# Start-up of the raw-Bass graph-attention layernorm kernel: PE warm-up matmuls on a zeroed tile and a new split of the first loads between the SP and ACT queues

A Trainium2 kernel in raw Bass, reviewed for correctness before it was run.

## The reference

~~~python
import numpy as np
import jax
import jax.numpy as jnp
def _softmax(x, axis=-1):
    return jax.nn.softmax(x, axis=axis)
def _gelu(x):
    return jax.nn.gelu(x, approximate=True)
def _silu(x):
    return jax.nn.silu(x)
def _sigmoid(x):
    return jax.nn.sigmoid(x)
def _layernorm(x, axis=-1, eps=1e-05):
    m = jnp.mean(x, axis=axis, keepdims=True)
    v = jnp.var(x, axis=axis, keepdims=True)
    return (x - m) / jnp.sqrt(v + eps)
def _scatter_add(tgt, idx, src, axis=0):
    return tgt.at[idx].add(src)
def _segment_sum(src, seg, n):
    return jax.ops.segment_sum(src, seg, n)
kernel_name = 'mk_adj_resnorm_d1_adj_r2_537992'
def setup_inputs(seed: int=0):
    np.random.seed(seed)
    _w = jnp.asarray
    def _rec_inputs():
        import jax
        import jax.numpy as jnp
        _gk = jax.random.key(seed)
        x = -0.0002422 + 1 * jax.random.normal(jax.random.fold_in(_gk, 1), (128, 128, 512), jnp.float32)
        _a = jax.random.bernoulli(jax.random.fold_in(_gk, 2), 0.125, (128, 128, 128))
        adj = _a.astype(jnp.int32)
        return (x, adj)
    x, adj = _rec_inputs()
    def _L0_gnn_setup():
        import jax, jax.numpy as jnp
        import numpy as np
        IN_DIM = 512
        OUT_DIM = 512
        BATCH = 128
        NUM_OBJS = 100
        key = jax.random.key(seed)
        k1, k2, k3, k4, k5 = jax.random.split(key, 5)
        stdv = 1.0 / np.sqrt(OUT_DIM)
        feature = jax.random.normal(k1, (BATCH, NUM_OBJS, IN_DIM), dtype=jnp.float32)
        graph = jax.random.randint(k2, (BATCH, NUM_OBJS, NUM_OBJS), 0, 2, dtype=jnp.int32)
        weight = jax.random.uniform(k3, (IN_DIM, OUT_DIM), dtype=jnp.float32, minval=-stdv, maxval=stdv)
        wq = jax.random.uniform(k4, (IN_DIM, OUT_DIM), dtype=jnp.float32, minval=-stdv, maxval=stdv)
        wk = jax.random.uniform(k5, (IN_DIM, OUT_DIM), dtype=jnp.float32, minval=-stdv, maxval=stdv)
        return {'feature': feature, 'graph': graph, 'weight': weight, 'wq': wq, 'wk': wk}
    _L0_gnn_all = _L0_gnn_setup()
    _L0_gnn_in = {k: v for k, v in _L0_gnn_all.items() if k in ('weight', 'wq', 'wk')}
    del _L0_gnn_all
    return {'x': x, 'adj': adj, 'L0_gnn_weight': _L0_gnn_in['weight'], 'L0_gnn_wq': _L0_gnn_in['wq'], 'L0_gnn_wk': _L0_gnn_in['wk']}
def reference(x, adj, L0_gnn_weight, L0_gnn_wq, L0_gnn_wk):
    import jax
    import jax.numpy as jnp
    def _L0_gnn_ref(feature, graph, weight, wq, wk):
        import jax, jax.numpy as jnp
        import numpy as np
        IN_DIM = 512
        OUT_DIM = 512
        BATCH = 128
        NUM_OBJS = 100
        output = jnp.einsum('bni,io->bno', feature, weight)
        q = jnp.einsum('bni,io->bno', feature, wq)
        k = jnp.einsum('bni,io->bno', feature, wk)
        alpha = jnp.einsum('bno,bmo->bnm', q, k)
        alpha = jnp.maximum(alpha, 0.0) * (graph != 0).astype(alpha.dtype)
        alpha = jax.nn.softmax(alpha, axis=1)
        return jnp.einsum('bnm,bmo->bno', alpha, output)
    x = _layernorm(x + _L0_gnn_ref(x, adj, L0_gnn_weight, L0_gnn_wq, L0_gnn_wk), axis=-1)
    return x
_drawn_inputs = setup_inputs
def setup_inputs(seed=0):
    import zlib
    import numpy as np
    out = dict(_drawn_inputs(seed))
    spreads = {}
    factors = {}
    for name, (base, spread) in spreads.items():
        noise = np.random.default_rng([zlib.crc32(name.encode()), seed]).standard_normal(out[name].shape)
        drawn = base * np.exp(spread * noise) if base else spread * noise
        out[name] = jnp.asarray(drawn.astype(out[name].dtype))
    for name, factor in factors.items():
        out[name] = (out[name] * factor).astype(out[name].dtype)
    return out
~~~

## The kernel before

This version passed the check below.

~~~python
from contextlib import ExitStack
import concourse.bass as bass
from concourse import mybir
F32 = mybir.dt.float32
F32R = mybir.dt.float32r
I32 = mybir.dt.int32
ALU = mybir.AluOpType
ACT = mybir.ActivationFunctionType
AX_X = mybir.AxisListType.X
P = 128
G = 4
BANK = 512
EPS = 1e-5
def graph_attention_layernorm(nc, xt, x, adjt, w, wqt, wkt, out):
    groups, _, chunks, cols = xt.shape
    nodes = x.shape[1]
    d = x.shape[2]
    assert nodes == P and chunks * P == d == BANK and cols == G * nodes and G == chunks == 4
    assert groups % 2 == 0 and groups >= 6
    last_group = groups - 1
    half = (d + nodes) // 2
    w_tail = half - nodes
    v_from = BANK - half
    alpha_from = v_from + d
    x_g = x.rearrange("(g b) n d -> g n b d", b=G)
    out_g = out.rearrange("(g b) n d -> g n b d", b=G)
    ctx = ExitStack()
    with ctx:
        def sb(name, shape, dt=F32):
            return ctx.enter_context(nc.sbuf_tensor(name, shape, dt))
        def sem(name):
            return ctx.enter_context(nc.semaphore(name))
        w_raw = sb("w_raw", [P, chunks, d])
        wqt_raw = sb("wqt_raw", [P, chunks, d])
        wkt_raw = sb("wkt_raw", [P, chunks, d])
        m_hi = sb("m_hi", [P, chunks, d], F32R)
        m_lo = sb("m_lo", [P, chunks, d], F32R)
        w_hi = sb("w_hi", [P, chunks, half], F32R)
        w_lo = sb("w_lo", [P, chunks, half], F32R)
        wy_hi = sb("wy_hi", [P, chunks, G, half], F32R)
        wy_lo = sb("wy_lo", [P, chunks, G, half], F32R)
        xt_in = [sb(f"xt_in{s}", [P, chunks, cols]) for s in range(2)]
        xt_hi = [sb(f"xt_hi{s}", [P, chunks, cols], F32R) for s in range(2)]
        xt_lo = [sb(f"xt_lo{s}", [P, chunks, cols], F32R) for s in range(2)]
        x_in = [sb(f"x_in{s}", [P, G, d]) for s in range(2)]
        adj_in = [sb(f"adj_in{s}", [P, cols], I32) for s in range(2)]
        result = x_in
        v_hi = sb("v_hi", [P, G, d], F32R)
        v_lo = sb("v_lo", [P, G, d], F32R)
        masked = sb("masked", [P, cols])
        shifted = sb("shifted", [P, cols])
        expd = sb("expd", [P, cols])
        prob = sb("prob", [P, cols])
        p_hi = sb("p_hi", [P, cols], F32R)
        p_lo = sb("p_lo", [P, cols], F32R)
        row_max = sb("row_max", [P, G])
        row_sum = sb("row_sum", [P, G])
        row_inv = sb("row_inv", [P, G])
        stats = sb("stats", [P, G, 6])
        mean_gap, mean_sum, square_sum = sb("mean_gap", [P, G]), sb("mean_sum", [P, G]), sb("square_sum", [P, G])
        gap_term, square_term = sb("gap_term", [P, G]), sb("square_term", [P, G])
        minus_mean = sb("minus_mean", [P, G])
        var_eps = sb("var_eps", [P, G])
        minus_half = sb("minus_half", [P, G])
        rstd = sb("rstd", [P, G])
        offset = sb("offset", [P, G])
        ignored = sb("ignored", [P, G])
        wq_hi, wq_lo, wk_hi, wk_lo = v_hi, v_lo, xt_hi[1], xt_lo[1]
        pair = [ctx.enter_context(nc.psum_tensor(f"pair{i}", [P, 2 * BANK], F32)) for i in range(4)]
        bank = [pair[i // 2][:, (i % 2) * BANK:(i % 2 + 1) * BANK] for i in range(8)]
        v_of = [pair[b][:, v_from:alpha_from] for b in range(G)]
        alpha_of = [pair[b][:, alpha_from:alpha_from + nodes] for b in range(G)]
        def attended(g_is_last, b):
            return bank[b if g_is_last else 4 + b]
        wqk_loaded = [sem(f"wqk_loaded{o}") for o in range(chunks)]
        w_loaded = sem("w_loaded")
        xt_loaded = [sem(f"xt_loaded{s}") for s in range(2)]
        x_loaded = [sem(f"x_loaded{s}") for s in range(2)]
        adj_loaded = [sem(f"adj_loaded{s}") for s in range(2)]
        stored = [sem(f"stored{s}") for s in range(2)]
        m_done = sem("m_done")
        yt_done = sem("yt_done")
        v_done = sem("v_done")
        v_head_done = sem("v_head_done")
        attn_done = sem("attn_done")
        wqk_hi_done = sem("wqk_hi_done")
        m_hi_done, w_hi_done = sem("m_hi_done"), sem("w_hi_done")
        xt_hi_done = sem("xt_hi_done")
        y_hi_done = sem("y_hi_done")
        v_hi_done = sem("v_hi_done")
        v_head_hi_done = sem("v_head_hi_done")
        exp_done = sem("exp_done")
        p_hi_done = sem("p_hi_done")
        normalised = sem("normalised")
        wqk_split, m_split, w_split = sem("wqk_split"), sem("m_split"), sem("w_split")
        xt_split = sem("xt_split")
        y_split = sem("y_split")
        v_split = sem("v_split")
        v_head_split = sem("v_head_split")
        masked_done = sem("masked_done")
        max_done, clamp_done, shift_done = sem("max_done"), sem("clamp_done"), sem("shift_done")
        sum_done, inv_done, prob_done, p_split = (
            sem("sum_done"), sem("inv_done"), sem("prob_done"), sem("p_split"))
        residual_done = sem("residual_done")
        stats_done = sem("stats_done")
        halves_added, terms_done, var_done = sem("halves_added"), sem("terms_done"), sem("var_done")
        half_set, rstd_done, offset_done = sem("half_set"), sem("rstd_done"), sem("offset_done")
        softmax_parts = [(0, 2), (2, 4)]
        norm_parts = [(0, 2), (2, 3), (3, 4)]
        block = ctx.enter_context(nc.Block())
        @block.sync
        def _(sp):
            def load_xt(g, s):
                sp.dma_start(xt_in[s][:, :, :], xt[g, :, :, :]).then_inc(xt_loaded[s], 16)
            def load_adj(g, s):
                sp.dma_start(adj_in[s][:, :], adjt[g, :, :]).then_inc(adj_loaded[s], 16)
            def load_x(g, s):
                sp.dma_start(x_in[s][:, :, :], x_g[g, :, :, :]).then_inc(x_loaded[s], 16)
            def group(g, s, use, next_xt=True):
                sp.wait_ge(masked_done, (g + 1) * G)
                load_adj(g + 2, s)
                if next_xt:
                    sp.wait_ge(xt_split, (g + 2) * chunks)
                    load_xt(g + 3, 1 - s)
                sp.wait_ge(normalised, g + 1)
                sp.dma_start(out_g[g, :, :, :], result[s][:, :, :]).then_inc(stored[s], 16)
                sp.wait_ge(stored[s], use * 16)
                load_x(g + 2, s)
            for o in range(chunks):
                sp.dma_start(wqt_raw[:, o, :], wqt[:, o, :]).then_inc(wqk_loaded[o], 16)
            sp.dma_start(w_raw[:, :, :], w).then_inc(w_loaded, 16)
            load_xt(1, 1)
            load_adj(0, 0)
            load_x(0, 0)
            load_adj(1, 1)
            load_x(1, 1)
            sp.wait_ge(xt_split, chunks)
            load_xt(2, 0)
            with sp.Fori(0, groups // 2 - 2) as r:
                group(r * 2, 0, r + 1)
                group(r * 2 + 1, 1, r + 1)
            group(last_group - 3, 0, groups // 2 - 1)
            group(last_group - 2, 1, groups // 2 - 1, next_xt=False)
            sp.wait_ge(normalised, last_group)
            sp.dma_start(out_g[last_group - 1, :, :, :], result[0][:, :, :]).then_inc(stored[0], 16)
            for n, (b0, b1) in enumerate(norm_parts):
                sp.wait_ge(normalised, last_group + n + 1)
                sp.dma_start(out_g[last_group, :, b0:b1, :], result[1][:, b0:b1, :]).then_inc(stored[1], 16)
            sp.wait_ge(stored[0], groups // 2 * 16)
            sp.wait_ge(stored[1], (groups // 2 - 1 + len(norm_parts)) * 16)
        @block.tensor
        def _(pe):
            for o in range(chunks):
                pe.wait_ge(wqk_split, 2 * (o + 1))
                for i in range(chunks):
                    c = slice(i * P, (i + 1) * P)
                    terms = [(wq_hi, wk_hi), (wq_hi, wk_lo), (wq_lo, wk_hi)]
                    for n, (q, k) in enumerate(terms):
                        last = nc.tensor.matmul(bank[4 + i], q[:, o, c], k[:, o, :], start=o == n == 0,
                                                stop=o == chunks - 1 and n == len(terms) - 1)
                    if o == chunks - 1:
                        last.then_inc(m_done, 1)
            def attend(b, last_one=False):
                c = slice(b * P, (b + 1) * P)
                terms = [(p_hi, v_hi), (p_hi, v_lo), (p_lo, v_hi)]
                for n, (p, v) in enumerate(terms):
                    last = nc.tensor.matmul(attended(last_one, b), p[:, c], v[:, b, :],
                                            start=n == 0, stop=n == len(terms) - 1)
                last.then_inc(attn_done, 1)
            def group(g, s, first=False, last_one=False):
                hi, lo = xt_hi[s], xt_lo[s]
                pe.wait_ge(xt_split, (g + 1) * chunks)
                for j in range(chunks):
                    if not first and j in (0, 2):
                        pe.wait_ge(masked_done, (g - 1) * G + j // 2 + 1)
                    c = slice(j * P, (j + 1) * P)
                    for i in range(chunks):
                        if first and j == 0:
                            pe.wait_ge(m_split, i + 1)
                        terms = [(m_hi, hi), (m_hi, lo), (m_lo, hi)]
                        for n, (m, t) in enumerate(terms):
                            last = nc.tensor.matmul(bank[j], m[:, i, c], t[:, i, :], start=i == n == 0,
                                                    stop=i == chunks - 1 and n == len(terms) - 1)
                    last.then_inc(yt_done, 1)
                if not first:
                    pe.wait_ge(p_split, g)
                    for b in range(G):
                        attend(b)
                def head(b, i):
                    return (pair[b][:, v_from:BANK],
                            [(hi, w_hi[:, i, :]), (hi, w_lo[:, i, :]), (lo, w_hi[:, i, :])])
                def tail(b, i):
                    return (pair[b][:, BANK:BANK + half],
                            [(hi, wy_hi[:, i, b, :]), (hi, wy_lo[:, i, b, :]), (lo, wy_hi[:, i, b, :])])
                def multiply(b, halves):
                    for i in range(chunks):
                        if first and b == 0:
                            pe.wait_ge(y_split, max(i + 1, 2))
                        for n in range(3):
                            for columns in halves:
                                to, terms = columns(b, i)
                                t, wy = terms[n]
                                last = nc.tensor.matmul(to, t[:, i, b * P:(b + 1) * P], wy, start=i == n == 0,
                                                        stop=i == chunks - 1 and n == 2)
                    return last
                if first:
                    pe.wait_ge(w_split, 2)
                else:
                    pe.wait_ge(y_split, (g + 1) * chunks)
                for b in range(G):
                    if not first and b >= 2:
                        pe.wait_ge(residual_done, (g - 1) * G + (b - 1) * 2)
                    multiply(b, [tail] if last_one else [head, tail]).then_inc(v_done, 1)
                if last_one:
                    for b in range(G + 1):
                        if b < G:
                            multiply(b, [head]).then_inc(v_head_done, 1)
                        if b >= 1:
                            n = [b0 <= b - 1 < b1 for b0, b1 in softmax_parts].index(True)
                            pe.wait_ge(p_split, last_group + n + 1)
                            pe.wait_ge(v_head_split, b)
                            attend(b - 1, last_one=True)
            group(0, 0, first=True)
            with pe.Fori(0, groups // 2 - 1) as r:
                group(r * 2 + 1, 1)
                group(r * 2 + 2, 0)
            group(last_group, 1, last_one=True)
        @block.scalar
        def _(act):
            for o in range(chunks):
                act.dma_start(wkt_raw[:, o, :], wkt[:, o, :]).then_inc(wqk_loaded[o], 16)
            act.dma_start(xt_in[0][:, :, :], xt[0, :, :, :]).then_inc(xt_loaded[0], 16)
            act.wait_ge(half_set, 1)
            nc.scalar.activation(ignored[:, :], minus_half[:, :], ACT.Exp)
            for o in range(chunks):
                act.wait_ge(wqk_loaded[o], 32)
                nc.scalar.copy(wq_hi[:, o, :], wqt_raw[:, o, :]).then_inc(wqk_hi_done, 1)
                nc.scalar.copy(wk_hi[:, o, :], wkt_raw[:, o, :]).then_inc(wqk_hi_done, 1)
            def split_xt(s, i):
                nc.scalar.copy(xt_hi[s][:, i, :], xt_in[s][:, i, :]).then_inc(xt_hi_done, 1)
            act.wait_ge(xt_loaded[0], 16)
            for i in range(chunks):
                split_xt(0, i)
            for i in range(chunks):
                act.wait_ge(m_done, i + 1)
                nc.scalar.copy(m_hi[:, i, :], bank[4 + i]).then_inc(m_hi_done, 1)
            act.wait_ge(w_loaded, 16)
            nc.scalar.copy(w_hi[:, :, :], w_raw[:, :, 0:half]).then_inc(w_hi_done, 1)
            for b in range(G):
                nc.scalar.copy(wy_hi[:, :, b, 0:w_tail], w_raw[:, :, half:d]).then_inc(w_hi_done, 1)
            def exponent(n, b0, b1):
                c = slice(b0 * P, b1 * P)
                act.wait_ge(shift_done, n)
                nc.scalar.activation(expd[:, c], shifted[:, c], ACT.Exp).then_inc(exp_done, 1)
            def split_p(n, b0, b1):
                c = slice(b0 * P, b1 * P)
                act.wait_ge(prob_done, n)
                nc.scalar.copy(p_hi[:, c], prob[:, c]).then_inc(p_hi_done, 1)
            def split_y(g, j):
                act.wait_ge(yt_done, g * chunks + j + 1)
                nc.scalar.copy(wy_hi[:, j, :, w_tail:half],
                               bank[j].rearrange("p (b n) -> p b n", b=G)).then_inc(y_hi_done, 1)
            def split_v(g, b):
                act.wait_ge(v_done, g * G + b + 1)
                nc.scalar.copy(v_hi[:, b, :], v_of[b]).then_inc(v_hi_done, 1)
            def split_v_tail(g, b):
                act.wait_ge(v_done, g * G + b + 1)
                nc.scalar.copy(v_hi[:, b, half:d], pair[b][:, BANK:BANK + w_tail]).then_inc(v_hi_done, 1)
            def split_v_head(b):
                act.wait_ge(v_head_done, b + 1)
                nc.scalar.copy(v_hi[:, b, 0:half], pair[b][:, v_from:BANK]).then_inc(v_head_hi_done, 1)
            def normalise(n, s, b0, b1, ends=True):
                act.wait_ge(offset_done, n)
                for b in range(b0, b1):
                    last = nc.scalar.activation(result[s][:, b, :], x_in[s][:, b, :], ACT.Identity,
                                                bias=offset[:, b:b + 1], scale=rstd[:, b:b + 1])
                if ends:
                    last.then_inc(normalised, 1)
            def group(g, s, use_next, first=False, last=False):
                if not last:
                    act.wait_ge(xt_loaded[1 - s], use_next * 16)
                    split_xt(1 - s, 0)
                    split_xt(1 - s, 1)
                split_y(g, 0)
                if not first:
                    exponent(g, 0, G)
                if not last:
                    split_xt(1 - s, 2)
                split_y(g, 1)
                if not first:
                    split_p(g, 0, G)
                if not last:
                    split_xt(1 - s, 3)
                split_y(g, 2)
                split_y(g, 3)
                if last:
                    return
                split_v(g, 0)
                if not first:
                    normalise(g, 1 - s, 0, 2, ends=False)
                split_v(g, 1)
                if not first:
                    normalise(g, 1 - s, 2, G)
                split_v(g, 2)
                split_v(g, 3)
            group(0, 0, 1, first=True)
            with act.Fori(0, groups // 2 - 1) as r:
                group(r * 2 + 1, 1, r + 2)
                group(r * 2 + 2, 0, r + 2)
            group(last_group, 1, 0, last=True)
            for b in range(3):
                split_v_tail(last_group, b)
            exponent(groups, *softmax_parts[0])
            split_v_tail(last_group, 3)
            normalise(last_group, 0, 0, 2, ends=False)
            split_p(groups, *softmax_parts[0])
            split_v_head(0)
            exponent(groups + 1, *softmax_parts[1])
            split_v_head(1)
            split_p(groups + 1, *softmax_parts[1])
            normalise(last_group, 0, 2, G)
            split_v_head(2)
            split_v_head(3)
            for n, part in enumerate(norm_parts):
                normalise(groups + n, 1, *part)
        @block.vector
        def _(dve):
            def split(lo, whole, hi):
                return nc.vector.tensor_tensor(lo, whole, hi.bitcast(F32), ALU.subtract)
            def split_xt(g, s, i):
                dve.wait_ge(xt_hi_done, g * chunks + i + 1)
                split(xt_lo[s][:, i, :], xt_in[s][:, i, :], xt_hi[s][:, i, :]).then_inc(xt_split, 1)
            for o in range(chunks):
                for n, (lo, whole, hi) in enumerate([(wq_lo, wqt_raw, wq_hi), (wk_lo, wkt_raw, wk_hi)]):
                    dve.wait_ge(wqk_hi_done, 2 * o + n + 1)
                    split(lo[:, o, :], whole[:, o, :], hi[:, o, :]).then_inc(wqk_split, 1)
            for i in range(chunks):
                split_xt(0, 0, i)
            for i in range(chunks):
                dve.wait_ge(m_hi_done, i + 1)
                split(m_lo[:, i, :], bank[4 + i], m_hi[:, i, :]).then_inc(m_split, 1)
            dve.wait_ge(w_hi_done, 1)
            split(w_lo[:, :, :], w_raw[:, :, 0:half], w_hi[:, :, :]).then_inc(w_split, 1)
            for b in range(G):
                dve.wait_ge(w_hi_done, b + 2)
                last_split = split(wy_lo[:, :, b, 0:w_tail], w_raw[:, :, half:d], wy_hi[:, :, b, 0:w_tail])
            last_split.then_inc(w_split, 1)
            def split_y(g, j):
                dve.wait_ge(y_hi_done, g * chunks + j + 1)
                split(wy_lo[:, j, :, w_tail:half], bank[j].rearrange("p (b n) -> p b n", b=G),
                      wy_hi[:, j, :, w_tail:half]).then_inc(y_split, 1)
            def split_v_and_mask(g, s, b):
                dve.wait_ge(v_hi_done, g * G + b + 1)
                split(v_lo[:, b, :], v_of[b], v_hi[:, b, :]).then_inc(v_split, 1)
                mask(s, b)
            def mask(s, b):
                c = slice(b * P, (b + 1) * P)
                nc.vector.scalar_tensor_tensor(out=masked[:, c], in0=adj_in[s][:, c], scalar=0.0,
                                               in1=alpha_of[b], op0=ALU.not_equal,
                                               op1=ALU.mult).then_inc(masked_done, 1)
            def split_v_tail_and_mask(b):
                dve.wait_ge(v_hi_done, last_group * G + b + 1)
                split(v_lo[:, b, half:d], pair[b][:, BANK:BANK + w_tail], v_hi[:, b, half:d]).then_inc(v_split, 1)
                mask(1, b)
            def split_v_head(b):
                dve.wait_ge(v_head_hi_done, b + 1)
                split(v_lo[:, b, 0:half], pair[b][:, v_from:BANK], v_hi[:, b, 0:half]).then_inc(v_head_split, 1)
            def by_batch(t, b0, b1):
                return t[:, b0 * P:b1 * P].rearrange("p (b n) -> p b n", b=b1 - b0)
            def over_n(t, b0, b1):
                return t[:, b0:b1].unsqueeze(2).to_broadcast([P, b1 - b0, nodes])
            def shift(n, masked_by, b0, b1):
                dve.wait_ge(masked_done, masked_by)
                nc.vector.reduce_max(row_max[:, b0:b1], by_batch(masked, b0, b1), AX_X).then_inc(max_done, 1)
                dve.wait_ge(max_done, n)
                nc.vector.tensor_scalar(row_max[:, b0:b1], row_max[:, b0:b1], 0.0, None,
                                        ALU.max).then_inc(clamp_done, 1)
                dve.wait_ge(clamp_done, n)
                nc.vector.scalar_tensor_tensor(out=by_batch(shifted, b0, b1), in0=by_batch(masked, b0, b1),
                                               scalar=0.0, in1=over_n(row_max, b0, b1), op0=ALU.max,
                                               op1=ALU.subtract).then_inc(shift_done, 1)
            def divide(n, b0, b1):
                dve.wait_ge(exp_done, n)
                nc.vector.reduce_sum(row_sum[:, b0:b1], by_batch(expd, b0, b1), AX_X).then_inc(sum_done, 1)
                dve.wait_ge(sum_done, n)
                nc.vector.reciprocal(row_inv[:, b0:b1], row_sum[:, b0:b1]).then_inc(inv_done, 1)
                dve.wait_ge(inv_done, n)
                nc.vector.tensor_tensor(by_batch(prob, b0, b1), by_batch(expd, b0, b1),
                                        over_n(row_inv, b0, b1), ALU.mult).then_inc(prob_done, 1)
            def split_p(n, b0, b1):
                c = slice(b0 * P, b1 * P)
                dve.wait_ge(p_hi_done, n)
                split(p_lo[:, c], prob[:, c], p_hi[:, c]).then_inc(p_split, 1)
            def residual(g, s, b, last_one):
                dve.wait_ge(attn_done, g * G + b + 1)
                nc.vector.tensor_tensor(x_in[s][:, b, :], attended(last_one, b), x_in[s][:, b, :],
                                        ALU.add).then_inc(residual_done, 1)
            def statistics(g, s, b):
                dve.wait_ge(residual_done, g * G + b + 1)
                nc.vector.bn_stats(stats[:, b, :], x_in[s][:, b, :]).then_inc(stats_done, 1)
            def moments(g, n, s, b0, b1, last_one=False):
                residual(g, s, b0, last_one)
                for b in range(b0 + 1, b1):
                    residual(g, s, b, last_one)
                    statistics(g, s, b - 1)
                statistics(g, s, b1 - 1)
                c = slice(b0, b1)
                mean_even, mean_odd = stats[:, c, 1], stats[:, c, 4]
                dve.wait_ge(stats_done, g * G + b1)
                nc.vector.tensor_tensor(mean_gap[:, c], mean_even, mean_odd, ALU.subtract)
                nc.vector.tensor_tensor(mean_sum[:, c], mean_even, mean_odd, ALU.add)
                nc.vector.tensor_tensor(square_sum[:, c], stats[:, c, 2], stats[:, c, 5],
                                        ALU.add).then_inc(halves_added, 1)
                dve.wait_ge(halves_added, n)
                nc.vector.scalar_tensor_tensor(out=gap_term[:, c], in0=mean_gap[:, c], scalar=0.25,
                                               in1=mean_gap[:, c], op0=ALU.mult, op1=ALU.mult)
                nc.vector.tensor_scalar(minus_mean[:, c], mean_sum[:, c], -0.5, None, ALU.mult)
                nc.vector.tensor_scalar(square_term[:, c], square_sum[:, c], 1.0 / d, EPS, ALU.mult,
                                        ALU.add).then_inc(terms_done, 1)
                dve.wait_ge(terms_done, n)
                nc.vector.tensor_tensor(var_eps[:, c], square_term[:, c], gap_term[:, c],
                                        ALU.add).then_inc(var_done, 1)
            def group(g, s, use, first=False, last=False):
                use_before = use if s == 1 else use - 1
                if not first:
                    split_v_and_mask(g - 1, 1 - s, G - 1)
                    shift(g, g * G, 0, G)
                split_y(g, 0)
                if not first:
                    divide(g, 0, G)
                split_y(g, 1)
                if not first:
                    split_p(g, 0, G)
                split_y(g, 2)
                if not last:
                    split_xt(g + 1, 1 - s, 0)
                    split_xt(g + 1, 1 - s, 1)
                split_y(g, 3)
                if not first:
                    dve.wait_ge(x_loaded[1 - s], use_before * 16)
                    moments(g - 1, g, 1 - s, 0, G)
                dve.wait_ge(adj_loaded[s], use * 16)
                if last:
                    return
                split_v_and_mask(g, s, 0)
                split_xt(g + 1, 1 - s, 2)
                split_xt(g + 1, 1 - s, 3)
                split_v_and_mask(g, s, 1)
                split_v_and_mask(g, s, 2)
            group(0, 0, 1, first=True)
            with dve.Fori(0, groups // 2 - 1) as r:
                group(r * 2 + 1, 1, r + 1)
                group(r * 2 + 2, 0, r + 2)
            group(last_group, 1, groups // 2, last=True)
            first_softmax, second_softmax = softmax_parts
            split_v_tail_and_mask(0)
            split_v_tail_and_mask(1)
            shift(groups, last_group * G + 2, *first_softmax)
            split_v_tail_and_mask(2)
            divide(groups, *first_softmax)
            split_v_tail_and_mask(3)
            shift(groups + 1, groups * G, *second_softmax)
            split_p(groups, *first_softmax)
            split_v_head(0)
            divide(groups + 1, *second_softmax)
            split_v_head(1)
            split_p(groups + 1, *second_softmax)
            split_v_head(2)
            dve.wait_ge(x_loaded[1], groups // 2 * 16)
            for n, part in enumerate(norm_parts):
                moments(last_group, groups + n, 1, *part, last_one=True)
                if n == 0:
                    split_v_head(3)
        @block.gpsimd
        def _(pool):
            nc.gpsimd.memset(minus_half[:, :], -0.5).then_inc(half_set, 1)
            pool.wait_ge(half_set, 1)
            def root(n, b0, b1):
                c = slice(b0, b1)
                pool.wait_ge(var_done, n)
                nc.gpsimd.tensor_tensor(rstd[:, c], var_eps[:, c], minus_half[:, c], ALU.pow).then_inc(rstd_done, 1)
                pool.wait_ge(rstd_done, n)
                nc.gpsimd.tensor_tensor(offset[:, c], minus_mean[:, c], rstd[:, c], ALU.mult).then_inc(offset_done, 1)
            with pool.Fori(0, groups - 1) as g:
                root(g + 1, 0, G)
            for n, part in enumerate(norm_parts):
                root(groups + n, *part)
def kernel(x, adj, L0_gnn_weight, L0_gnn_wq, L0_gnn_wk):
    import numpy as np
    import concourse.bacc as bacc
    from concourse.bass_utils import run_bass_kernel_spmd
    x, adj = np.asarray(x), np.asarray(adj)
    batch, nodes, d = x.shape
    groups, chunks = batch // G, d // P
    def rows_in_chunks(m):
        m = np.asarray(m)
        return np.ascontiguousarray(m.reshape(chunks, P, m.shape[1]).transpose(1, 0, 2))
    arrays = {
        "xt": np.ascontiguousarray(x.reshape(groups, G, nodes, chunks, P).transpose(0, 4, 3, 1, 2)
                                   ).reshape(groups, P, chunks, G * nodes),
        "x": np.ascontiguousarray(x),
        "adjt": np.ascontiguousarray(adj.reshape(groups, G, nodes, nodes).transpose(0, 3, 1, 2)
                                     ).reshape(groups, nodes, G * nodes),
        "w": rows_in_chunks(L0_gnn_weight),
        "wqt": rows_in_chunks(np.asarray(L0_gnn_wq).T),
        "wkt": rows_in_chunks(np.asarray(L0_gnn_wk).T),
    }
    nc = bacc.Bacc("TRN2", target_bir_lowering=False, num_devices=1)
    args = {k: nc.dram_tensor(f"in_{k}", a.shape, mybir.dt.from_np(a.dtype), kind="ExternalInput").ap()
            for k, a in arrays.items()}
    out = nc.dram_tensor("out_y", x.shape, F32, kind="ExternalOutput").ap()
    graph_attention_layernorm(nc, **args, out=out)
    r = run_bass_kernel_spmd(nc, [{f"in_{k}": a for k, a in arrays.items()}], core_ids=[0])
    return r.results[0]["out_y"]
~~~

## The change

The change shortens the start of the kernel. While the first weights are still in flight, TensorE runs sixteen bf16 matmuls on a zeroed tile, so that its clock gate has already opened when the real `wq`·`wk` products begin. The opening loads are also redistributed. ACT issues only the first two `wkt` chunks and can turn to its copies sooner, while SP issues the other two and the first `xt` group ahead of `w`.

~~~diff
--- before.py
+++ after.py
@@ -2,16 +2,18 @@
 import concourse.bass as bass
 from concourse import mybir
 F32 = mybir.dt.float32
 F32R = mybir.dt.float32r
+BF16 = mybir.dt.bfloat16
 I32 = mybir.dt.int32
 ALU = mybir.AluOpType
 ACT = mybir.ActivationFunctionType
 AX_X = mybir.AxisListType.X
 P = 128
 G = 4
 BANK = 512
 EPS = 1e-5
+WARM_UP = 16
 def graph_attention_layernorm(nc, xt, x, adjt, w, wqt, wkt, out):
     groups, _, chunks, cols = xt.shape
     nodes = x.shape[1]
     d = x.shape[2]
@@ -64,8 +66,9 @@
         minus_half = sb("minus_half", [P, G])
         rstd = sb("rstd", [P, G])
         offset = sb("offset", [P, G])
         ignored = sb("ignored", [P, G])
+        zeros = sb("zeros", [P, BANK], BF16)
         wq_hi, wq_lo, wk_hi, wk_lo = v_hi, v_lo, xt_hi[1], xt_lo[1]
         pair = [ctx.enter_context(nc.psum_tensor(f"pair{i}", [P, 2 * BANK], F32)) for i in range(4)]
         bank = [pair[i // 2][:, (i % 2) * BANK:(i % 2 + 1) * BANK] for i in range(8)]
         v_of = [pair[b][:, v_from:alpha_from] for b in range(G)]
@@ -104,8 +107,9 @@
         residual_done = sem("residual_done")
         stats_done = sem("stats_done")
         halves_added, terms_done, var_done = sem("halves_added"), sem("terms_done"), sem("var_done")
         half_set, rstd_done, offset_done = sem("half_set"), sem("rstd_done"), sem("offset_done")
+        zeros_set = sem("zeros_set")
         softmax_parts = [(0, 2), (2, 4)]
         norm_parts = [(0, 2), (2, 3), (3, 4)]
         block = ctx.enter_context(nc.Block())
         @block.sync
@@ -127,8 +131,11 @@
                 sp.wait_ge(stored[s], use * 16)
                 load_x(g + 2, s)
             for o in range(chunks):
                 sp.dma_start(wqt_raw[:, o, :], wqt[:, o, :]).then_inc(wqk_loaded[o], 16)
+                if o >= 2:
+                    sp.dma_start(wkt_raw[:, o, :], wkt[:, o, :]).then_inc(wqk_loaded[o], 16)
+            load_xt(0, 0)
             sp.dma_start(w_raw[:, :, :], w).then_inc(w_loaded, 16)
             load_xt(1, 1)
             load_adj(0, 0)
             load_x(0, 0)
@@ -149,8 +156,11 @@
             sp.wait_ge(stored[0], groups // 2 * 16)
             sp.wait_ge(stored[1], (groups // 2 - 1 + len(norm_parts)) * 16)
         @block.tensor
         def _(pe):
+            pe.wait_ge(zeros_set, 1)
+            for _ in range(WARM_UP):
+                nc.tensor.matmul(bank[0], zeros[:, 0:P], zeros[:, :], start=True, stop=True)
             for o in range(chunks):
                 pe.wait_ge(wqk_split, 2 * (o + 1))
                 for i in range(chunks):
                     c = slice(i * P, (i + 1) * P)
@@ -226,11 +236,10 @@
                 group(r * 2 + 2, 0)
             group(last_group, 1, last_one=True)
         @block.scalar
         def _(act):
-            for o in range(chunks):
+            for o in range(2):
                 act.dma_start(wkt_raw[:, o, :], wkt[:, o, :]).then_inc(wqk_loaded[o], 16)
-            act.dma_start(xt_in[0][:, :, :], xt[0, :, :, :]).then_inc(xt_loaded[0], 16)
             act.wait_ge(half_set, 1)
             nc.scalar.activation(ignored[:, :], minus_half[:, :], ACT.Exp)
             for o in range(chunks):
                 act.wait_ge(wqk_loaded[o], 32)
@@ -473,8 +482,9 @@
                     split_v_head(3)
         @block.gpsimd
         def _(pool):
             nc.gpsimd.memset(minus_half[:, :], -0.5).then_inc(half_set, 1)
+            nc.gpsimd.memset(zeros[:, :], 0.0).then_inc(zeros_set, 1)
             pool.wait_ge(half_set, 1)
             def root(n, b0, b1):
                 c = slice(b0, b1)
                 pool.wait_ge(var_done, n)
~~~

## The check

The check is the build for the chip, then a run in the instruction-level simulator with its race detector on. The run must end, and the outputs must be finite and agree with the reference within bounds. The ways it can end:

A. it passes
B. a data race: two accesses to the same memory (SBUF, PSUM or DRAM) that nothing orders, a PSUM bank conflict among them
C. a semaphore race: a wait that different increments can meet, or an increment or clear that is not ordered with a wait and can change what the wait sees
D. deadlock or hang: instructions wait on each other for ever, whether the build finds the cycle, the simulator stops, or the run times out
E. NaN or inf turns up in an output or on the way
F. wrong values: finite, but they differ from the reference by more than the check allows
G. a read of memory that was never written or still holds another tile's data, or an access out of bounds
H. the build refuses the kernel: no space, an operand or instruction that the hardware rules do not allow, or a check of the builder such as low-precision accumulation
I. the chip stops the program with an error

## The review, before the run

**Warm-up output, bank 0.** `nc.tensor.matmul(bank[0], zeros[:, 0:P], zeros[:, :], start=True, stop=True)` writes `pair[0][:, 0:512]`.
- The m products that follow use `bank[4 + i]`, so they do not touch this bank.
- The next writer is the yT product of group 0 at j = 0. It is on the same engine, and its `start=i == n == 0` overwrites the zeros and clears the written-bits.
- The first readers are ACT and DVE in `split_y(0, 0)`, behind `yt_done` ≥ 1 and `y_hi_done` ≥ 1. The increment of `yt_done` sits on a later PE matmul.
- The Trainium skill's TensorE page says matmuls start and complete in program order. The passing version already relies on this, since at most the last matmul of an accumulation chain carries an increment.
- No other engine touches PSUM before `m_done`, so there is no bank conflict.
- Each warm-up matmul opens and closes its own group, so no accumulation is left pending.

**`zeros`.** Pool is the only writer: `nc.gpsimd.memset(zeros[:, :], 0.0).then_inc(zeros_set, 1)` covers all 512 columns. PE is the only reader, after `pe.wait_ge(zeros_set, 1)`. The tile is never reused or aliased. Pool waits for nothing before this memset, so PE cannot hang there. `zeros_set` has one increment and one wait.

**`wqk_loaded[o]`.**
- For o = 0, 1, SP loads `wqt` (16) and ACT loads `wkt` (16).
- For o = 2, 3, both loads come from SP, again 16 + 16.
- The only wait is `act.wait_ge(wqk_loaded[o], 32)`. It needs both full counts, so a partial mix of the two cannot meet it.
- Each chunk of `wkt` is still loaded exactly once: `range(2)` on ACT and `o >= 2` on SP.

**`xt_loaded[0]` and `xt_in[0]`.**
- ACT's own load is gone, and SP's `load_xt(0, 0)` replaces it with the same slot, source and increment.
- The next load into the slot is `load_xt(2, 0)`, behind `sp.wait_ge(xt_split, chunks)`.
- The four increments of `xt_split` follow DVE's `split_xt(0, 0, i)`, which follows ACT's copies, which follow `act.wait_ge(xt_loaded[0], 16)`. The second load and its increment are therefore ordered after the first wait and after both readers.
- Later waits of `use_next * 16` count as before: group 1 waits for 32 with r = 0.

**Deadlock.** SP issues all its opening loads with no wait before `sp.wait_ge(xt_split, chunks)`. ACT's waits on `wqk_loaded`, the first on `xt_loaded[0]` and the one on `w_loaded` are all fed by SP instructions above that wait and, for `wqk_loaded[0]` and `wqk_loaded[1]`, also by ACT's own loads above its waits. No cycle arises. Moving `xt` ahead of `w` changes only timing.

**Aliases.** `wq_hi` is `v_hi` and `wk_hi` is `xt_hi[1]`. The raw loads go into `wqt_raw`, `wkt_raw`, `xt_in` and `w_raw`, none of which is aliased. The reordering leaves the aliases alone.

**Space.** The large tiles come to about 190,500 bytes per partition and the small ones to a few hundred. `zeros` adds 1,024, for about 191,900. The Trainium skill's SBUF page gives about 208 KiB usable, which is 212,992. Even 192 KiB (196,608) would hold it. There are 52 semaphores in total, against the 256 on the core, of which some are reserved.

**Operands.** Stationary is [128, 128] and moving is [128, 512], both bf16. The output is 512 fp32 columns, exactly one bank. Two bf16 operands into fp32 PSUM is the ordinary form. `for _ in range(WARM_UP)` rebinds a name local to the PE function only.

**Numerics.** Zero times zero is finite and is overwritten. No real operand changes.

**Least trusted place.** The sixteen unsynchronised overwrites of bank 0 deserve the least trust. The old kernel had same-engine accumulations without a wait, but hardly a bare overwrite by `start=True` with no reader between. PE's program order covers that case too.

Chances: A 94%, B 2%, C 1%, D 0.5%, E 0.3%, F 0.5%, G 0.5%, H 1%, I 0.2%.

Forecast: A

## The result

The version passed the check.

## Which parts matter

Each of these was run through the same check:

- the change without its part at lines 131 to 131 (from `sp.dma_start(w_raw[:, :, :], w).then_inc(w_loaded, 16)`) of the kernel before: deadlocked ("DeadlockException: Deadlock detected! / simulate(): machine quiescent with 66 timeline(s) still parked — deadlock: /   core 0 I-1145: parked on SemWait { wait: SyncWait { sync_type: semaphore, id: 118, ant_name: Some("wqk_hi_done"), wait_mode: sem_ge_imm, wait_value: Some(5), wait_reg: None }, receive_overhead_ns: 7 }")
- the change without its part at lines 153 to 153 (from `for o in range(chunks):`) of the kernel before: passed the check
- the change without its part at lines 230 to 477 (from `for o in range(chunks):`) of the kernel before: failed with a data race ("RaceCondition: Single-core race (core 0) / WRITE(wkt_raw) without proper synchronization with prior op WRITE(wkt_raw) that updates wqk_loaded2 to 32, but this WRITE only waited on wqk_loaded2 >= 0. Both are SDMA packets (numbered per (queue, engine) ring, over the whole run, in the order their producers registered them): prior is packets on HWDGE queue of Activation (qActDynamicHW) engines 0,1,2,3,4,5,6,7,8,9,10,11,12,13,14,15 (#2 on engine 0); current is packets on HWDGE queue of SP (qSPDynamicHW) engines 0,1,2,3,4,5,6,7,8,9,10,11,12,13,14,15 (#3 on eng")

## Why

The version passes because each load that moved still has exactly one issuer, each count still reaches the value its wait asks for, and the overwrite of bank 0 is ordered by PE's program order. The runs with a part left out bear this out for the loads.

**Four `wkt` chunks over two queues.** ACT now loads o = 0, 1 (`for o in range(2):`). SP loads o = 2, 3 under `if o >= 2:`. Each `wqk_loaded[o]` receives 16 from `wqt` and 16 from `wkt`, and the only wait is `act.wait_ge(wqk_loaded[o], 32)`. Two transfers share one semaphore here. That is safe because 32 is the sum of both, so the wait cannot pass on a mix of partial counts.

- **Too few loads.** Without the SP part, nothing loads chunks 2 and 3 of `wkt`, nor `xt` group 0. That run deadlocked. The parked wait it prints is `wqk_hi_done` at 5. In code order ACT comes first: at o = 2 it waits for 32 on `wqk_loaded[2]`, which gets only the 16 from `wqt`. DVE's wait for `2 * o + n + 1` = 5, at o = 2, n = 0, then waits for the copy that ACT never reaches.
- **Too many loads.** Without the ACT and Pool part, ACT still issues all four chunks while SP issues 2 and 3 as well. That run stopped on a data race. ACT's write of `wkt_raw` took `wqk_loaded2` to 32, and SP's write of `wkt_raw` had waited only on `wqk_loaded2 >= 0`. The line range also takes out Pool's memset of `zeros`, so `pe.wait_ge(zeros_set, 1)` would have had no increment. The race was reported first.

**`xt` group 0.** `load_xt(0, 0)` replaces ACT's load one for one, so `xt_loaded[0]` still reaches 16 once. SP refills the slot only after `sp.wait_ge(xt_split, chunks)`. That wait follows DVE's splits, which follow ACT's copies, which follow `act.wait_ge(xt_loaded[0], 16)`. Had `load_xt(0, 0)` been placed below that wait, SP would have waited on a chain that starts with its own later instruction (not run).

**Warm-up and `zeros`.** Pool writes the whole tile and increments `zeros_set` once. PE waits for it before the first matmul. Dropping that wait would let PE read a tile that nothing orders after the memset (not run).

**Bank 0.** The warm-up leaves zeros in `bank[0]`. The `wq`·`wk` products use `bank[4 + i]`. The first real write to bank 0 is group 0's product at j = 0, with `start=i == n == 0`, on the same engine, so it overwrites. ACT reads only after `yt_done` ≥ 1. The sixteen warm-up matmuls follow each other with no wait, and the race detector accepted them. On a chip, a first product without `start` would have added to zeros (not run).

The run without the warm-up matmuls also passed, so correctness does not depend on them.

**What is not settled.** No run shows a time, so whether the warm-up or the new load order saves anything is unknown. The space and semaphore counts were not tested near their limits.

## On a chip

The pass says nothing of whether PE is really warm when the first `wq`·`wk` product starts. By the Trainium skill's TensorE page the clock opens after about 3.4 µs of sustained work and closes again after an idle window, and the wait for the weights lies between the warm-up and the first product. That the result is right on a chip rests on the semaphores and PE's program order in the code; no chip run is shown.

## The review in hindsight

The forecast of A was right. The step that decided it was the count for `wqk_loaded[o]`: 16 + 16 for every chunk, one wait for 32, and each `wkt` chunk "loaded exactly once: `range(2)` on ACT and `o >= 2` on SP". The two failing runs with a part left out are the two ways that count can break, one load too few and one too many.

The review named the sixteen overwrites of bank 0 as the place of least trust and closed it by PE's program order. The pass agrees. The run without the warm-up matmuls shows that nothing later depends on them.

The check that SP issues all its opening loads before its first wait also held. It is what keeps the moved `load_xt(0, 0)` out of a cycle.

## What to carry to other kernels

When loads move from one queue to another, list each chunk with its issuer and check that every chunk has exactly one. The runs above show a missing issuer ending in a deadlock and a doubled one in a data race. When two DMAs in flight together share a semaphore, check that the wait asks for the sum of their full increments and that no further DMA can add to the count while they are in flight, since an intermediate value does not tell which bytes have landed. For scratch matmuls, check that the next real product into the same bank starts with an overwrite, and that any reader waits for that product.
